# A change to a kernel

A Trainium2 kernel in raw Bass. Each change is traced through the code before it is run; then its result is given, and at the end why.

## The inputs

From the reference program:

~~~python
kernel_name = 'mk_prb_d2_jaxref_r4_1a1d88'
~~~

The reference program's inputs, by name, type and shape:

~~~text
L0_attn_x: float32 [8, 512, 256]
L0_attn_Wq: float32 [256, 256]
L0_attn_Wk: float32 [256, 256]
L0_attn_Wv: float32 [256, 256]
L0_attn_Wg: float32 [256, 256]
L0_attn_Wgt: float32 [256, 16]
L0_attn_Wo: float32 [256, 256]
L0_ffn_gate_w: float32 [256, 8]
L0_ffn_w1: float32 [8, 256, 128]
L0_ffn_w2: float32 [8, 128, 256]
L0_ffn_w3: float32 [8, 256, 128]
L1_attn_W_in: float32 [1024, 256]
L1_attn_conv_w: float32 [512, 1, 4]
L1_attn_conv_b: float32 [512]
L1_attn_W_x: float32 [33, 512]
L1_attn_W_dt: float32 [512, 1]
L1_attn_b_dt: float32 [512]
L1_attn_A_log: float32 [512, 16]
L1_attn_D_param: float32 [512]
L1_attn_W_out: float32 [256, 512]
L1_ffn_gamma_light: float32 [256]
L1_ffn_wq_light: float32 [256, 512]
L1_ffn_wkv_light: float32 [256, 1024]
L1_ffn_wo_light: float32 [512, 256]
L1_ffn_q_routing_token: float32 [256]
L1_ffn_kv_routing_token: float32 [256]
L1_ffn_gamma_heavy: float32 [256]
L1_ffn_wq_heavy: float32 [256, 512]
L1_ffn_wkv_heavy: float32 [1024, 256]
L1_ffn_wo_heavy: float32 [512, 256]
~~~

## The kernel

This version passes the check below. Parts that the changes do not touch are left out, as marked.

~~~python
from contextlib import ExitStack
import numpy as np
import concourse.bass as bass
from concourse import mybir
from concourse.alu_op_type import AluOpType as ALU
F32 = mybir.dt.float32
ACT = mybir.ActivationFunctionType
X_AXIS = mybir.AxisListType.X
P = 128
B, T, D = 8, 512, 256
NT = T // P
ND = D // P
H, HD, CH = 16, 16, 64
HG = 4
E, HID = 8, 128
EG = 2
DI, DS, CONV = 512, 16, 4
NB = DI // P
AH, DH = 8, 64
HIDA = AH * DH
NA = HIDA // P
NQ = 256
K_FETCH = NQ * 9 / 8
ROUTE_ITERS = 50
LN_EPS, RMS_EPS = 1e-5, 1e-6
LN_EXP_TABLE = 6
class Own:
    def __init__(self, eng, sem):
        self.eng, self.sem, self.n = eng, sem, 0
# ... lines 30 to 33 left out
    def need(self, n):
        self.eng.wait_ge(self.sem, n)
    def now(self, ins):
        self.need(self(ins))
# ... lines 38 to 40 left out
def mid(ap, n):
    p, a = ap.shape
    return ap.unsqueeze(1).broadcast_to([p, n, a])
def clear(nc, sems):
    nums = [s.num for s in sems.values()]
    nc.gpsimd.sem_clear(range(min(nums), max(nums) + 1))
    nc.all_engine_barrier()
def layer0(nc, x, w, scr, PB, const, load_ln_exp):
    ctx = ExitStack()
    with ctx:
        def sb(name, shape):
            return ctx.enter_context(nc.sbuf_tensor(name, [P, *shape], F32))
# ... lines 53 to 58 left out
        tri, bdmask, before = sb("tri", [CH]), sb("bdmask", [CH]), sb("before", [E, E])
        half = sb("half", [P])
        X, XN, XT = sb("X", [NT, D]), sb("XN", [NT, D]), sb("XT", [ND, T])
# ... lines 62 to 64 left out
        VG, SM = sb("VG", [NT, 2 * D]), sb("SM", [NT, H + E])
        QT, KT = sb("QT", [NT, HG, P]), sb("KT", [NT, HG, P])
# ... lines 67 to 71 left out
        ER = sb("ER", [4, NT, H])
# ... lines 73 to 75 left out
        SG, OGT = sb("SG", [NT, D]), sb("OGT", [ND, T])
        HS, HH, HT = sb("HS", [2, 4, HID]), sb("HH", [2, 4, HID]), sb("HT", [2, 4, P])
# ... lines 78 to 83 left out
        s = {n: ctx.enter_context(nc.semaphore("a_" + n)) for n in names.split()}
# ... lines 85 to 131 left out
        ident = const["ident"]
# ... lines 133 to 177 left out
                def mm(out, lhsT, rhs, start=True, stop=True):
                    return pe.matmul(out, lhsT, rhs, start=start, stop=stop)
# ... lines 180 to 405 left out
                dve.tensor_copy(XT[:, 1], PB[1][:]).then_inc(s["xT_sb"], 1)
# ... lines 407 to 540 left out
def routing(nc, scr, PB, const):
    with ExitStack() as ctx:
        def sb(name, shape):
            return ctx.enter_context(nc.sbuf_tensor(name, [P, *shape], F32))
# ... lines 545 to 547 left out
        s = {n: ctx.enter_context(nc.semaphore("r_" + n)) for n in
             "s_in const_g es_a mins_v part_v r_ps keys_v rows_ps rows_v stored".split()}
        with nc.Block() as block:
# ... lines 551 to 560 left out
            def _(pool):
                pool.memset(first[:], T / K_FETCH).then_inc(s["const_g"], 1)
                pool.memset(kinv[:], 1.0 / K_FETCH).then_inc(s["const_g"], 1)
            @block.scalar
            def _(act):
                act.wait_ge(s["s_in"], 16)
                act.activation(es[:], s0[:], ACT.Exp).then_inc(s["es_a"], 1)
# ... lines 568 to 577 left out
            def _(dve):
                dve.wait_ge(s["es_a"], 1)
                dve.wait_ge(s["const_g"], 2)
                for i in range(1, ROUTE_ITERS + 1):
# ... lines 582 to 588 left out
                    dve.wait_ge(s["mins_v"], i)
                    dve.tensor_reduce(part[:], mins[:], X_AXIS, ALU.add).then_inc(s["part_v"], 1)
                dve.wait_ge(s["rows_ps"], 1)
                dve.tensor_copy(rows[0:B * NT], PB[2][0:B * NT, 0:P]).then_inc(s["rows_v"], 1)
        clear(nc, s)
def merged(*streams):
    at = sorted((i / len(s), n, i) for n, s in enumerate(streams) for i in range(len(s)))
    return [streams[n][i] for _, n, i in at]
def layer1(nc, out, w, scr, PB, const, load_ln_exp):
    SLOTS = 3
    NSC = DS * 2
    TILES = 2 * NT
    ITEMS = 2 * NT + NT * AH
    def tile_of(m):
        return m // 2 if m < 2 * NT else NT + (m - 2 * NT) // AH
    def last_of_tile(m):
        return 0 <= m < ITEMS and (m == ITEMS - 1 or tile_of(m + 1) != tile_of(m))
    STEPS = ITEMS + 7
    ADD_DVE = 3
    def added_by_dve(n):
        return n // 2 % ADD_DVE == 0
    def adds(n, dve):
        return sum(added_by_dve(i) == dve for i in range(n))
    projections = [(kind, what, i) for kind in range(2) for what in "qkv" for i in range(4)]
    proj = [("proj", i) for i in range(len(projections))]
    EARLY = 12
    plan = merged([("scan", n) for n in range(NSC + 2)],
                  proj[EARLY:] + [("att", q) for q in range(STEPS)])
    with ExitStack() as ctx:
        def sb(name, shape):
            return ctx.enter_context(nc.sbuf_tensor(name, [P, *shape], F32))
        Win, Wx, Wout = sb("Win", [ND, 2 * DI]), sb("Wx", [NB, 2 * DS + 1]), sb("Wout", [NB, D])
        cw, cb, Wdt, bdt, Dp = sb("cw", [NB, CONV]), sb("cb", [NB]), sb("Wdt", [NB]), sb("bdt", [NB]), sb("Dp", [NB])
        A = sb("A", [NB, DS])
# ... lines 623 to 625 left out
        before = sb("before1", [T + 3 * P])
        half = sb("half1", [NT])
        X, XN = sb("X1", [NT, D]), sb("XN1", [NT, D])
        XT, XRT = sb("XT1", [ND, T]), sb("XRT", [ND, T])
        XR = sb("XR", [NT, D])
        O, OT = XR[:, 0:2].rearrange("p t d -> p (t d)"), XR[:, 2:4].rearrange("p t d -> p (t d)")
        U, SZ, DEL, DU = (sb(n, [NB, T]) for n in ("U", "SZ", "DEL", "DU"))
        YA = U
        pool_of_probs = sb("probs", [NB * (T + CONV - 1)])
        XP = pool_of_probs[:].rearrange("p (b t) -> p b t", b=NB)
        PR = pool_of_probs[:, 0:2 * T].rearrange("p (a t) -> p a t", a=2)
        PT = pool_of_probs[:, 2 * T:4 * T].rearrange("p (a t) -> p a t", a=2)
        SSM = sb("SSM", [T])
        BC, DTB = sb("BC", [SLOTS, 2, T]), sb("DTB", [T])
        DA, HB2, HC2 = sb("DA", [2, 2, T]), sb("HB", [2, 2, T]), sb("HC", [2, 2, T])
        HB = [HB2[:, 0], HB2[:, 1], XT[:]]
        HC = [HC2[:, 0], HC2[:, 1], XN[:].rearrange("p (j t) d -> p j (t d)", j=2)]
        KR, KC = sb("KR", [T]), sb("KC", [NT])
        ahead, ties, sel = sb("ahead", [NT]), sb("ties", [NT]), sb("sel", [NT])
        ssq, fx = sb("ssq1", [NT]), sb("fx", [NT])
        Q, K, V = ([sb(f"{n}{i}", [4, T]) for i in range(2)] for n in ("Qa", "Ka", "Va"))
        act_junk, KJ = sb("act_junk", [2, D]), HC2[:, 0]
        nmax, sums, rec = sb("nmax", [3, 4]), sb("sums", [TILES, AH]), sb("rec", [TILES, AH])
        names = """w_in own_v own_a own_g x_in xn_in key_in xT_ps xT_sb ssq_a ssq_v pow_g xr_v xrT_ps xrT_sb
            in_ps in_a conv_v u_a sz_a ssm_ps ssm_a ssm_st dt_in pad_g soft_a del_g du_g
            bc_in0 bc_in1 bc_in2 dA_a dbu_g scan_v hc_v skip_v add_v add_g
            pj_ps pj_a pj_v s_ps max_v exp_a pt_ps pt_a av_ps on_v ot_ps ot_a yo_ps yo_v ym_v y_ps x_v stored"""
        s = {n: ctx.enter_context(nc.semaphore("b_" + n)) for n in names.split()}
        loaded = []
        with nc.Block() as block:
# ... lines 656 to 694 left out
            def _(act):
                act.wait_ge(s["w_in"], loaded[0])
                act.activation(A[:], A[:], ACT.Exp).then_inc(s["own_a"], 1)
            @block.vector
            def _(dve):
                own = Own(dve, s["own_v"])
                dve.wait_ge(s["own_a"], 1)
                own(dve.tensor_scalar(A[:], A[:], -1.0, None, ALU.mult))
                for i in range(2):
                    for W in (Wq[i], Wk[i], Wv[i]):
                        for k in range(ND):
                            own(dve.tensor_scalar(W[:, k], W[:, k], gamma[:, i, k:k + 1], None, ALU.mult))
                own.need(own.n)
        clear(nc, s)
        ident = const["ident"]
        with nc.Fori(0, B) as b:
          with nc.Block() as block:
            @block.sync
            def _(sp):
# ... lines 714 to 716 left out
                sp.dma_start(KC[:], scr["key"][bass.ds(b, 1), :, :].rearrange("o p t -> p (o t)")) \
                  .then_inc(s["key_in"], 16)
                sp.dma_start(KR[:], scr["keyrow"][bass.ds(b, 1), :].broadcast_to([P, T])).then_inc(s["key_in"], 16)
                sp.wait_ge(s["ssm_a"], 1)
                sp.dma_start(scr["ssm"][:], SSM[0:2 * DS + 1]).then_inc(s["ssm_st"], 16)
                sp.wait_ge(s["ssm_st"], 16)
                sp.dma_start(DTB[:], scr["ssm"][0:1, :].broadcast_to([P, T])).then_inc(s["dt_in"], 16)
                for st in range(DS):
                    if st >= SLOTS:
                        sp.wait_ge(s["dbu_g"], 2 * (st - SLOTS + 1))
                        sp.wait_ge(s["hc_v"], 2 * (st - SLOTS + 1))
                    sp.dma_start(BC[:, st % SLOTS], scr["ssm"][1 + st:2 * DS + 1:DS, :].unsqueeze(0)
                                 .broadcast_to([P, 2, T])).then_inc(s[f"bc_in{st % SLOTS}"], 16)
                sp.wait_ge(s["x_v"], NT)
                sp.dma_start(out[bass.ds(b, 1), :, :].rearrange("o (t p) d -> p (o t) d", p=P), X[:]) \
                  .then_inc(s["stored"], 16)
                sp.wait_ge(s["stored"], 16)
            def bc_loaded(eng, st):
                eng.wait_ge(s[f"bc_in{st % SLOTS}"], 16 * (st // SLOTS + 1))
            def add_state(eng, n, done):
                st, g = divmod(n, 2)
                eng.wait_ge(s["hc_v"], n + 1)
                if st:
                    dve = added_by_dve(n - 2)
                    eng.wait_ge(s["add_v" if dve else "add_g"], adds(n - 1, dve))
                eng.tensor_tensor(YA[:, 2 * g:2 * g + 2], YA[:, 2 * g:2 * g + 2], HC[n % 3], ALU.add) \
                   .then_inc(s[done], 1)
            @block.gpsimd
            def _(pool):
                pool.memset(XP[:, :, 0:CONV - 1], 0.0).then_inc(s["pad_g"], 1)
                pool.wait_ge(s["ssq_v"], 1)
                pool.tensor_tensor(fx[:], ssq[:], half[:], ALU.pow).then_inc(s["pow_g"], 1)
                pool.wait_ge(s["soft_a"], NB)
                for k in range(NB):
                    pool.tensor_tensor(DEL[:, k], DEL[:, k], DU[:, k], ALU.add).then_inc(s["del_g"], 1)
                for k in range(NB):
                    pool.wait_ge(s["del_g"], k + 1)
                    pool.tensor_tensor(DU[:, k], DEL[:, k], U[:, k], ALU.mult).then_inc(s["du_g"], 1)
                pool.wait_ge(s["du_g"], NB)
                pool.wait_ge(s["skip_v"], NB)
                for n in range(NSC + 2):
                    if n < NSC:
                        st, g = divmod(n, 2)
                        bc_loaded(pool, st)
                        if n >= 3:
                            pool.wait_ge(s["hc_v"], n - 2)
                        pool.tensor_tensor(HB[n % 3], DU[:, 2 * g:2 * g + 2], mid(BC[:, st % SLOTS, 0], 2),
                                           ALU.mult).then_inc(s["dbu_g"], 1)
                    if n >= 2 and not added_by_dve(n - 2):
                        add_state(pool, n - 2, "add_g")
            @block.tensor
            def _(pe):
                def mm(out, lhsT, rhs, start=True, stop=True):
                    return pe.matmul(out, lhsT, rhs, start=start, stop=stop)
                pe.wait_ge(s["xn_in"], 16)
                for t in range(NT):
                    for k in range(ND):
                        q = pe.transpose(PB[k][:, t * P:(t + 1) * P], XN[:, t, k * P:(k + 1) * P], ident[:])
                q.then_inc(s["xT_ps"], 1)
                for n in range(2 * NB):
                    if n == 0:
                        pe.wait_ge(s["xT_sb"], 2)
                    if n >= 4:
                        pe.wait_ge(s["in_a"], n - 3)
                    for k in range(ND):
                        q = mm(PB[4 + n % 4][:], Win[:, k, n * P:(n + 1) * P], XT[:, k], k == 0, k == ND - 1)
                    q.then_inc(s["in_ps"], 1)
                for t in range(NT):
                    pe.wait_ge(s["xr_v"], t + 1)
                    for k in range(ND):
                        q = pe.transpose(PB[2 + k][:, t * P:(t + 1) * P], XR[:, t, k * P:(k + 1) * P], ident[:])
                q.then_inc(s["xrT_ps"], 1)
                pe.wait_ge(s["xrT_sb"], 2)
                def project(i):
                    kind, what, j = projections[i]
                    if i < 4:
                        pe.wait_ge(s["in_a"], 2 * NB)
                    else:
                        pe.wait_ge(s["pj_v" if i % 2 else "pj_a"], (i - 4) // 2 + 1)
                    for k in range(ND):
                        if what == "v":
                            q = mm(PB[2 + i % 4][:], XRT[:, k, j * P:(j + 1) * P], Wv[kind][:, k], k == 0, k == ND - 1)
                        else:
                            W = (Wq if what == "q" else Wk)[kind]
                            q = mm(PB[2 + i % 4][:], W[:, k, j * P:(j + 1) * P], XRT[:, k], k == 0, k == ND - 1)
                    q.then_inc(s["pj_ps"], 1)
                def attend(q):
                    m = q
                    if m < ITEMS:
                        par, bank = m % 2, PB[3 + m % 3]
                        rows = slice(DH * par, DH * (par + 1))
                        if m == 0:
                            pe.wait_ge(s["pj_a"], len(proj) // 2)
                            pe.wait_ge(s["pj_v"], len(proj) // 2)
                        if m >= 3:
                            pe.wait_ge(s["exp_a"], m - 2)
                        if m < 2 * NT:
                            cols = slice(m // 2 * P, (m // 2 + 1) * P)
                            for j in range(4):
                                i = mm(bank[:, j * P:(j + 1) * P], Q[0][rows, j, cols], K[0][rows, j, cols])
                        else:
                            t, h = divmod(m - 2 * NT, AH)
                            i = mm(bank[:], Q[1][rows, h // 2, t * P:(t + 1) * P], K[1][rows, h // 2])
                        i.then_inc(s["s_ps"], 1)
                    m = q - 2
                    if 0 <= m < ITEMS:
                        pe.wait_ge(s["exp_a"], m + 1)
                        if m >= 2:
                            pe.wait_ge(s["pt_a"], m - 1)
                        for j in range(4):
                            i = pe.transpose(PB[6 + m % 2][:, j * P:(j + 1) * P], PR[:, m % 2, j * P:(j + 1) * P],
                                             ident[:])
                        i.then_inc(s["pt_ps"], 1)
                    m = q - 3
                    if 0 <= m < ITEMS:
                        a = tile_of(m)
                        pe.wait_ge(s["pt_a"], m + 1)
                        if a >= 2 and a != tile_of(m - 1):
                            pe.wait_ge(s["on_v"], a - 1)
                        for j in range(4):
                            if m < 2 * NT:
                                h = m % 2 + 2 * j
                                i = mm(PB[1 + a % 2][:, h * DH:(h + 1) * DH], PT[:, m % 2, j * P:(j + 1) * P],
                                       V[0][:, m // 2, h * DH:(h + 1) * DH])
                            else:
                                h = (m - 2 * NT) % AH
                                i = mm(PB[1 + a % 2][:, h * DH:(h + 1) * DH], PT[:, m % 2, j * P:(j + 1) * P],
                                       V[1][:, j, h * DH:(h + 1) * DH], j == 0, j == 3)
                        i.then_inc(s["av_ps"], 1)
                    if last_of_tile(q - 5):
                        a = tile_of(q - 5)
                        pe.wait_ge(s["on_v"], a + 1)
                        if a:
                            pe.wait_ge(s["yo_v"], a)
                        for j in range(NA):
                            i = pe.transpose(PB[0][:, j * P:(j + 1) * P], O[:, j * P:(j + 1) * P], ident[:])
                        i.then_inc(s["ot_ps"], 1)
                    if last_of_tile(q - 6):
                        a = tile_of(q - 6)
                        pe.wait_ge(s["ot_a"], a + 1)
                        for j in range(NA):
                            i = mm(PB[0][:, 0:D], OT[:, j * P:(j + 1) * P], Wo[a // NT][:, j], j == 0, j == NA - 1)
                        i.then_inc(s["yo_ps"], 1)
                for i in range(6):
                    project(i)
                for k in range(NB):
                    pe.wait_ge(s["u_a"], k + 1)
                    q = mm(PB[0][0:2 * DS + 1], Wx[:, k], U[:, k], k == 0, k == NB - 1)
                q.then_inc(s["ssm_ps"], 1)
                for i in range(6, EARLY):
                    project(i)
                for what, i in plan:
                    if what == "proj":
                        project(i)
                    elif what == "att":
                        if i == 0:
                            pe.wait_ge(s["ssm_a"], 1)
                        attend(i)
                pe.wait_ge(s["ym_v"], NB)
                pe.wait_ge(s["yo_v"], TILES)
                for t in range(NT):
                    for k in range(NB):
                        q = mm(PB[t][:, 0:D], DU[:, k, t * P:(t + 1) * P], Wout[:, k], k == 0, k == NB - 1)
                    q.then_inc(s["y_ps"], 1)
            @block.scalar
            def _(act):
                own = Own(act, s["own_a"])
                def project(i):
                    if i % 2:
                        return
                    kind, what, j = projections[i]
                    act.wait_ge(s["pj_ps"], i + 1)
                    dst = {"q": Q, "k": K, "v": V}[what][kind]
                    act.activation(dst[:, j], PB[2 + i % 4][:], ACT.Copy, scale=DH ** -0.5 if what == "q" else 1.0) \
                        .then_inc(s["pj_a"], 1)
                act.wait_ge(s["xT_ps"], 1)
                act.activation(XT[:, 0], PB[0][:], ACT.Copy).then_inc(s["xT_sb"], 1)
                act.wait_ge(s["xn_in"], 16)
                for t in range(NT):
                    if t >= 2:
                        act.wait_ge(s["ssq_a"], t - 1)
                    act.activation(act_junk[:, t % 2], XN[:, t], ACT.Square, accum_out=ssq[:, t:t + 1]) \
                        .then_inc(s["ssq_a"], 1)
                for k in range(NB):
                    act.wait_ge(s["in_ps"], k + 1)
                    act.activation(XP[:, k, CONV - 1:], PB[4 + k][:], ACT.Copy)
                    act.activation(DEL[:, k], PB[4 + k][:], ACT.Identity, bias=cb[:, k:k + 1],
                                   scale=cw[:, k, CONV - 1:CONV]).then_inc(s["in_a"], 1)
                act.wait_ge(s["xrT_ps"], 1)
                act.activation(XRT[:, 0], PB[2][:], ACT.Copy).then_inc(s["xrT_sb"], 1)
                for k in range(NB):
                    act.wait_ge(s["in_ps"], NB + k + 1)
                    act.activation(SZ[:, k], PB[4 + k][:], ACT.Silu).then_inc(s["in_a"], 1)
                for k in range(NB):
                    act.wait_ge(s["conv_v"], k + 1)
                    act.activation(U[:, k], DEL[:, k], ACT.Silu).then_inc(s["u_a"], 1)
                load_ln_exp(act)
                project(0)
                project(2)
                project(4)
                act.wait_ge(s["ssm_ps"], 1)
                act.activation(SSM[0:2 * DS + 1], PB[0][0:2 * DS + 1], ACT.Copy).then_inc(s["ssm_a"], 1)
                for i in range(6, EARLY, 2):
                    project(i)
                act.wait_ge(s["dt_in"], 16)
                act.wait_ge(s["u_a"], NB)
                for k in range(NB):
                    own(act.activation(DEL[:, k], DTB[:], ACT.Abs, bias=bdt[:, k:k + 1], scale=Wdt[:, k:k + 1]))
                    own(act.activation(DU[:, k], DTB[:], ACT.Relu, bias=bdt[:, k:k + 1], scale=Wdt[:, k:k + 1]))
                own.need(own.n)
                own.now(act.activation(DEL[:], DEL[:], ACT.Exp, scale=-1.0))
                for k in range(NB):
                    act.activation(DEL[:, k], DEL[:, k], ACT.Ln, bias=1.0).then_inc(s["soft_a"], 1)
                def decay(n):
                    st, g = divmod(n, 2)
                    if n == 0:
                        act.wait_ge(s["du_g"], NB)
                    if n >= 2:
                        act.wait_ge(s["scan_v"], n - 1)
                    for j in range(2):
                        q = act.activation(DA[:, n % 2, j, 1:], DEL[:, 2 * g + j, 1:], ACT.Exp,
                                           scale=A[:, 2 * g + j, st:st + 1])
                    q.then_inc(s["dA_a"], 1)
                def attend(q):
                    m = q - 1
                    if 0 <= m < ITEMS:
                        act.wait_ge(s["max_v"], m + 1)
                        if m >= 2:
                            act.wait_ge(s["pt_ps"], m - 1)
                        par, bank, a = m % 2, PB[3 + m % 3], tile_of(m)
                        if m < 2 * NT:
                            for j in range(4):
                                i = act.activation(PR[:, par, j * P:(j + 1) * P], bank[:, j * P:(j + 1) * P],
                                                   ACT.Exp, bias=nmax[:, m % 3, j:j + 1],
                                                   accum_out=sums[:, a, par + 2 * j:par + 2 * j + 1])
                        else:
                            h = (m - 2 * NT) % AH
                            i = act.activation(PR[:, par], bank[:], ACT.Exp, bias=nmax[:, m % 3, 0:1],
                                               accum_out=sums[:, a, h:h + 1])
                        i.then_inc(s["exp_a"], 1)
                    m = q - 2
                    if 0 <= m < ITEMS:
                        act.wait_ge(s["pt_ps"], m + 1)
                        if m >= 2:
                            act.wait_ge(s["av_ps"], m - 1)
                        act.activation(PT[:, m % 2], PB[6 + m % 2][:], ACT.Copy).then_inc(s["pt_a"], 1)
                    if last_of_tile(q - 5):
                        act.wait_ge(s["ot_ps"], tile_of(q - 5) + 1)
                        act.activation(OT, PB[0][:], ACT.Copy).then_inc(s["ot_a"], 1)
                for what, i in plan:
                    if what == "proj":
# ... lines 968 to 973 left out
            def _(dve):
                own = Own(dve, s["own_v"])
                dve.wait_ge(s["xT_ps"], 1)
                dve.tensor_copy(XT[:, 1], PB[1][:]).then_inc(s["xT_sb"], 1)
                dve.wait_ge(s["ssq_a"], NT)
                dve.tensor_scalar(ssq[:], ssq[:], 1e-24, None, ALU.max).then_inc(s["ssq_v"], 1)
                dve.wait_ge(s["pow_g"], 1)
                dve.wait_ge(s["xn_in"], 16)
                for t in range(NT):
                    dve.tensor_scalar(XR[:, t], XN[:, t], fx[:, t:t + 1], D ** 0.5, ALU.mult, ALU.mult) \
                        .then_inc(s["xr_v"], 1)
                dve.wait_ge(s["xrT_ps"], 1)
                dve.tensor_copy(XRT[:, 1], PB[3][:]).then_inc(s["xrT_sb"], 1)
                dve.wait_ge(s["pad_g"], 1)
                dve.wait_ge(s["in_a"], NB)
                for c in range(CONV - 1):
                    for k in range(NB):
                        i = dve.scalar_tensor_tensor(out=DEL[:, k], in0=XP[:, k, c:c + T], scalar=cw[:, k, c:c + 1],
                                                     in1=DEL[:, k], op0=ALU.mult, op1=ALU.add)
                        if c == CONV - 2:
                            i.then_inc(s["conv_v"], 1)
                        else:
                            own(i)
                    if c < CONV - 2:
                        own.need(own.n)
                def project(i):
                    if i % 2 == 0:
                        return
                    kind, what, j = projections[i]
                    dve.wait_ge(s["pj_ps"], i + 1)
                    dst = {"q": Q, "k": K, "v": V}[what][kind]
                    if what == "q":
                        q = dve.tensor_scalar(dst[:, j], PB[2 + i % 4][:], DH ** -0.5, None, ALU.mult)
                    else:
                        q = dve.tensor_copy(dst[:, j], PB[2 + i % 4][:])
                    q.then_inc(s["pj_v"], 1)
                for i in range(1, 6, 2):
                    project(i)
                dve.wait_ge(s["key_in"], 32)
                for t in range(NT):
                    own.need(own.n)
                    own(dve.tensor_scalar(KJ[:, 0], KR[:], KC[:, t:t + 1], None, ALU.is_gt, ALU.add,
                                          accum_out=ahead[:, t:t + 1]))
                    own(dve.scalar_tensor_tensor(out=KJ[:, 1], in0=KR[:], scalar=KC[:, t:t + 1],
                                                 in1=before[:, (3 - t) * P:(3 - t) * P + T],
                                                 op0=ALU.is_equal, op1=ALU.mult, accum_out=ties[:, t:t + 1]))
                own.need(own.n)
                own.now(dve.tensor_tensor(ahead[:], ahead[:], ties[:], ALU.add))
                own(dve.tensor_scalar(sel[:], ahead[:], NQ - 0.5, None, ALU.is_lt))
                sel_ready = own.n
                dve.wait_ge(s["x_in"], 16)
                for i in range(7, EARLY, 2):
                    project(i)
                dve.wait_ge(s["du_g"], NB)
                dve.wait_ge(s["ssm_ps"], 1)
                for k in range(NB):
                    dve.tensor_scalar(YA[:, k], U[:, k], Dp[:, k:k + 1], None, ALU.mult).then_inc(s["skip_v"], 1)
                def gate():
                    dve.wait_ge(s["add_v"], adds(NSC, True))
                    dve.wait_ge(s["add_g"], adds(NSC, False))
                    for k in range(NB):
                        dve.tensor_tensor(DU[:, k], YA[:, k], SZ[:, k], ALU.mult).then_inc(s["ym_v"], 1)
                def scan(n):
                    dve.wait_ge(s["dA_a"], n + 1)
                    dve.wait_ge(s["dbu_g"], n + 1)
                    h = HB[n % 3].rearrange("p j t -> p (j t)")
                    dve.tensor_tensor_scan(h, DA[:, n % 2].rearrange("p j t -> p (j t)"), h, 0.0,
                                           ALU.mult, ALU.add).then_inc(s["scan_v"], 1)
                def times_c(n):
                    st = n // 2
# ... lines 1044 to 1051 left out
                def attend(q):
                    m = q
                    if m < ITEMS:
                        dve.wait_ge(s["s_ps"], m + 1)
                        if m >= 3:
                            dve.wait_ge(s["exp_a"], m - 2)
                        if m < 2 * NT:
                            i = dve.tensor_reduce(nmax[:, m % 3], PB[3 + m % 3][:].rearrange("p (j i) -> p j i", j=4),
                                                  X_AXIS, ALU.max, negate=True)
                        else:
                            i = dve.tensor_reduce(nmax[:, m % 3, 0:1], PB[3 + m % 3][:], X_AXIS, ALU.max, negate=True)
                        i.then_inc(s["max_v"], 1)
                    m = q - 4
                    if last_of_tile(m):
                        a = tile_of(m)
                        own.now(dve.reciprocal(rec[:, a], sums[:, a]))
                        if a >= NT:
                            own.now(dve.tensor_scalar(rec[:, a], rec[:, a], sel[:, a - NT:a - NT + 1], None, ALU.mult))
                        dve.wait_ge(s["av_ps"], m + 1)
                        if a:
                            dve.wait_ge(s["ot_ps"], a)
                        dve.tensor_tensor(O.rearrange("p (h d) -> p h d", h=AH),
                                          PB[1 + a % 2][:].rearrange("p (h d) -> p h d", h=AH), bc(rec[:, a], DH),
                                          ALU.mult).then_inc(s["on_v"], 1)
                    if last_of_tile(q - 6):
                        a = tile_of(q - 6)
                        dve.wait_ge(s["yo_ps"], a + 1)
                        if a >= NT:
                            dve.wait_ge(s["yo_v"], a - NT + 1)
                        dve.tensor_tensor(X[:, a % NT], X[:, a % NT], PB[0][:, 0:D], ALU.add).then_inc(s["yo_v"], 1)
                for what, i in plan:
                    if what == "proj":
                        project(i)
                    elif what == "att":
                        attend(i)
                    else:
                        if i < NSC:
                            scan(i)
                        if 0 <= i - 1 < NSC:
                            times_c(i - 1)
                        if 0 <= i - 2 < NSC and added_by_dve(i - 2):
                            add_state(dve, i - 2, "add_v")
                        if i == NSC + 1:
                            gate()
                dve.wait_ge(s["yo_v"], TILES)
                for t in range(NT):
                    dve.wait_ge(s["y_ps"], t + 1)
                    dve.tensor_tensor(X[:, t], X[:, t], PB[t][:, 0:D], ALU.add).then_inc(s["x_v"], 1)
          clear(nc, s)
def build(nc, out, w):
    x = w["L0_attn_x"]
    scr = {
        "x1": nc.dram_tensor("x1_scratch", [B, T, D], F32).ap(),
        "xn2": nc.dram_tensor("xn2_scratch", [B, T, D], F32).ap(),
        "s": nc.dram_tensor("s_scratch", [B, P, NT], F32).ap(),
        "key": nc.dram_tensor("key_scratch", [B, P, NT], F32).ap(),
        "keyrow": nc.dram_tensor("keyrow_scratch", [B, T], F32).ap(),
        "ssm": nc.dram_tensor("ssm_scratch", [2 * DS + 1, T], F32).ap(),
    }
    def load_ln_exp(act):
        act.add_instruction(mybir.InstLoadActFuncSet(name=nc.get_next_instruction_name(), act_func_set_id=LN_EXP_TABLE,
                                                     ins=[], outs=[]))
    with ExitStack() as ctx:
        PB = [ctx.enter_context(nc.psum_tensor(f"bank{i}", [P, 512], F32)) for i in range(8)]
        ident = ctx.enter_context(nc.sbuf_tensor("ident", [P, P], F32))
        made = ctx.enter_context(nc.semaphore("ident_made"))
        with nc.Block() as block:
            @block.gpsimd
            def _(pool):
                pool.memset(ident[:], 0.0).then_inc(made, 1)
                pool.wait_ge(made, 1)
                pool.affine_select(out=ident[:], in_=ident[:], compare_op=ALU.not_equal, fill=1.0, base=0,
                                   pattern=[[-1, P]], channel_multiplier=1).then_inc(made, 1)
                pool.wait_ge(made, 2)
# ... lines 1126 to 1129 left out
_INS = ["L0_attn_x", "L0_attn_Wq", "L0_attn_Wk", "L0_attn_Wv", "L0_attn_Wg", "L0_attn_Wgt", "L0_attn_Wo",
# ... lines 1131 to 1135 left out
_TRANSPOSED = ("L1_attn_W_in", "L1_attn_W_x", "L1_attn_W_out", "L1_ffn_wkv_heavy")
_COLUMNS = ("L1_attn_conv_b", "L1_attn_W_dt", "L1_attn_b_dt", "L1_attn_D_param", "L1_ffn_gamma_light",
            "L1_ffn_gamma_heavy")
def kernel(**inputs):
# ... lines 1140 to 1143 left out
    for name in _INS:
# ... lines 1145 to 1148 left out
        w[name] = nc.dram_tensor(f"in_{name}", a.shape, mybir.dt.from_np(a.dtype), kind="ExternalInput").ap()
    out = nc.dram_tensor("out", (B, T, D), F32, kind="ExternalOutput").ap()
# ... lines 1151 to 1154 left out
~~~

## The check

Each version is built for the chip and then run in the instruction-level simulator with its race detector on. The run must end, and the outputs must be finite and agree with the reference within bounds. A version can fail by a data race, a semaphore race, a deadlock, NaN or inf, wrong values, a read of memory that it has not written, or a refusal by the build. The simulator fills memory that was never written with NaN and refuses most reads of bytes that still belong to an earlier tile.

## Change 1, to the kernel above

~~~diff
--- before.py
+++ after.py
@@ -604,16 +604,18 @@
     def last_of_tile(m):
         return 0 <= m < ITEMS and (m == ITEMS - 1 or tile_of(m + 1) != tile_of(m))
     STEPS = ITEMS + 7
-    ADD_DVE = 3
+    ADD_DVE = 2
+    def out_bank(t):
+        return 3 + (ITEMS - 3 + t // 2) % 3
     def added_by_dve(n):
         return n // 2 % ADD_DVE == 0
     def adds(n, dve):
         return sum(added_by_dve(i) == dve for i in range(n))
     projections = [(kind, what, i) for kind in range(2) for what in "qkv" for i in range(4)]
     proj = [("proj", i) for i in range(len(projections))]
-    EARLY = 12
-    plan = merged([("scan", n) for n in range(NSC + 2)],
-                  proj[EARLY:] + [("att", q) for q in range(STEPS)])
+    LATE = 9
+    others = proj + [("att", q) for q in range(STEPS)]
+    plan = merged([("scan", n) for n in range(NSC + 2)], others[:-LATE]) + others[-LATE:]
     with ExitStack() as ctx:
         def sb(name, shape):
             return ctx.enter_context(nc.sbuf_tensor(name, [P, *shape], F32))
@@ -636,7 +638,8 @@
         PR = pool_of_probs[:, 0:2 * T].rearrange("p (a t) -> p a t", a=2)
         PT = pool_of_probs[:, 2 * T:4 * T].rearrange("p (a t) -> p a t", a=2)
         SSM = sb("SSM", [T])
-        BC, DTB = sb("BC", [SLOTS, 2, T]), sb("DTB", [T])
+        BC = sb("BC", [SLOTS, 2, T])
+        Wxdt = sb("Wxdt", [NB, P])
         DA, HB2, HC2 = sb("DA", [2, 2, T]), sb("HB", [2, 2, T]), sb("HC", [2, 2, T])
         HB = [HB2[:, 0], HB2[:, 1], XT[:]]
         HC = [HC2[:, 0], HC2[:, 1], XN[:].rearrange("p (j t) d -> p j (t d)", j=2)]
@@ -647,7 +650,7 @@
         act_junk, KJ = sb("act_junk", [2, D]), HC2[:, 0]
         nmax, sums, rec = sb("nmax", [3, 4]), sb("sums", [TILES, AH]), sb("rec", [TILES, AH])
         names = """w_in own_v own_a own_g x_in xn_in key_in xT_ps xT_sb ssq_a ssq_v pow_g xr_v xrT_ps xrT_sb
-            in_ps in_a conv_v u_a sz_a ssm_ps ssm_a ssm_st dt_in pad_g soft_a del_g du_g
+            in_ps in_a conv_v u_a ssm_ps ssm_a ssm_st dt_ps z_v abs_a pad_g soft_a del_v du_v wout_v
             bc_in0 bc_in1 bc_in2 dA_a dbu_g scan_v hc_v skip_v add_v add_g
             pj_ps pj_a pj_v s_ps max_v exp_a pt_ps pt_a av_ps on_v ot_ps ot_a yo_ps yo_v ym_v y_ps x_v stored"""
         s = {n: ctx.enter_context(nc.semaphore("b_" + n)) for n in names.split()}
@@ -700,6 +703,8 @@
                 own = Own(dve, s["own_v"])
                 dve.wait_ge(s["own_a"], 1)
                 own(dve.tensor_scalar(A[:], A[:], -1.0, None, ALU.mult))
+                for k in range(NB):
+                    own(dve.tensor_copy(Wxdt[:, k], Wx[:, k, 0:1].broadcast_to([P, P])))
                 for i in range(2):
                     for W in (Wq[i], Wk[i], Wv[i]):
                         for k in range(ND):
@@ -720,17 +725,20 @@
                 sp.wait_ge(s["ssm_a"], 1)
                 sp.dma_start(scr["ssm"][:], SSM[0:2 * DS + 1]).then_inc(s["ssm_st"], 16)
                 sp.wait_ge(s["ssm_st"], 16)
-                sp.dma_start(DTB[:], scr["ssm"][0:1, :].broadcast_to([P, T])).then_inc(s["dt_in"], 16)
                 for st in range(DS):
                     if st >= SLOTS:
                         sp.wait_ge(s["dbu_g"], 2 * (st - SLOTS + 1))
                         sp.wait_ge(s["hc_v"], 2 * (st - SLOTS + 1))
                     sp.dma_start(BC[:, st % SLOTS], scr["ssm"][1 + st:2 * DS + 1:DS, :].unsqueeze(0)
                                  .broadcast_to([P, 2, T])).then_inc(s[f"bc_in{st % SLOTS}"], 16)
-                sp.wait_ge(s["x_v"], NT)
-                sp.dma_start(out[bass.ds(b, 1), :, :].rearrange("o (t p) d -> p (o t) d", p=P), X[:]) \
-                  .then_inc(s["stored"], 16)
-                sp.wait_ge(s["stored"], 16)
+                for t in range(NT):
+                    if t < NT - 1:
+                        sp.wait_ge(s["wout_v"], t + 1)
+                    else:
+                        sp.wait_ge(s["x_v"], 1)
+                    sp.dma_start(out[bass.ds(b, 1), t * P:(t + 1) * P, :].rearrange("o p d -> p (o d)"), X[:, t]) \
+                      .then_inc(s["stored"], 16)
+                sp.wait_ge(s["stored"], 16 * NT)
             def bc_loaded(eng, st):
                 eng.wait_ge(s[f"bc_in{st % SLOTS}"], 16 * (st // SLOTS + 1))
             def add_state(eng, n, done):
@@ -746,22 +754,18 @@
                 pool.memset(XP[:, :, 0:CONV - 1], 0.0).then_inc(s["pad_g"], 1)
                 pool.wait_ge(s["ssq_v"], 1)
                 pool.tensor_tensor(fx[:], ssq[:], half[:], ALU.pow).then_inc(s["pow_g"], 1)
-                pool.wait_ge(s["soft_a"], NB)
-                for k in range(NB):
-                    pool.tensor_tensor(DEL[:, k], DEL[:, k], DU[:, k], ALU.add).then_inc(s["del_g"], 1)
-                for k in range(NB):
-                    pool.wait_ge(s["del_g"], k + 1)
-                    pool.tensor_tensor(DU[:, k], DEL[:, k], U[:, k], ALU.mult).then_inc(s["du_g"], 1)
-                pool.wait_ge(s["du_g"], NB)
-                pool.wait_ge(s["skip_v"], NB)
                 for n in range(NSC + 2):
                     if n < NSC:
                         st, g = divmod(n, 2)
                         bc_loaded(pool, st)
+                        if n < 2:
+                            pool.wait_ge(s["du_v"], 2 * n + 2)
                         if n >= 3:
                             pool.wait_ge(s["hc_v"], n - 2)
                         pool.tensor_tensor(HB[n % 3], DU[:, 2 * g:2 * g + 2], mid(BC[:, st % SLOTS, 0], 2),
                                            ALU.mult).then_inc(s["dbu_g"], 1)
+                    if n == 2:
+                        pool.wait_ge(s["skip_v"], NB)
                     if n >= 2 and not added_by_dve(n - 2):
                         add_state(pool, n - 2, "add_g")
             @block.tensor
@@ -773,19 +777,27 @@
                     for k in range(ND):
                         q = pe.transpose(PB[k][:, t * P:(t + 1) * P], XN[:, t, k * P:(k + 1) * P], ident[:])
                 q.then_inc(s["xT_ps"], 1)
+                pe.wait_ge(s["xT_sb"], 2)
                 for n in range(2 * NB):
-                    if n == 0:
-                        pe.wait_ge(s["xT_sb"], 2)
-                    if n >= 4:
+                    if n == NB:
+                        for t in range(NT):
+                            pe.wait_ge(s["xr_v"], t + 1)
+                            for k in range(ND):
+                                q = pe.transpose(PB[2 + k][:, t * P:(t + 1) * P], XR[:, t, k * P:(k + 1) * P],
+                                                 ident[:])
+                        q.then_inc(s["xrT_ps"], 1)
+                    if n >= NB:
                         pe.wait_ge(s["in_a"], n - 3)
                     for k in range(ND):
                         q = mm(PB[4 + n % 4][:], Win[:, k, n * P:(n + 1) * P], XT[:, k], k == 0, k == ND - 1)
                     q.then_inc(s["in_ps"], 1)
-                for t in range(NT):
-                    pe.wait_ge(s["xr_v"], t + 1)
-                    for k in range(ND):
-                        q = pe.transpose(PB[2 + k][:, t * P:(t + 1) * P], XR[:, t, k * P:(k + 1) * P], ident[:])
-                q.then_inc(s["xrT_ps"], 1)
+                for k in range(NB):
+                    pe.wait_ge(s["u_a"], k + 1)
+                    q = mm(PB[1][0:2 * DS + 1], Wx[:, k], U[:, k], k == 0, k == NB - 1)
+                q.then_inc(s["ssm_ps"], 1)
+                for k in range(NB):
+                    q = mm(PB[0][:], Wxdt[:, k], U[:, k], k == 0, k == NB - 1)
+                q.then_inc(s["dt_ps"], 1)
                 pe.wait_ge(s["xrT_sb"], 2)
                 def project(i):
                     kind, what, j = projections[i]
@@ -857,27 +869,25 @@
                         for j in range(NA):
                             i = mm(PB[0][:, 0:D], OT[:, j * P:(j + 1) * P], Wo[a // NT][:, j], j == 0, j == NA - 1)
                         i.then_inc(s["yo_ps"], 1)
-                for i in range(6):
-                    project(i)
-                for k in range(NB):
-                    pe.wait_ge(s["u_a"], k + 1)
-                    q = mm(PB[0][0:2 * DS + 1], Wx[:, k], U[:, k], k == 0, k == NB - 1)
-                q.then_inc(s["ssm_ps"], 1)
-                for i in range(6, EARLY):
-                    project(i)
+                def scan_out(t):
+                    if t == 0:
+                        pe.wait_ge(s["ym_v"], NB)
+                    pe.wait_ge(s["exp_a"], ITEMS - 2 + t // 2)
+                    for k in range(NB):
+                        q = mm(PB[out_bank(t)][:, t % 2 * D:(t % 2 + 1) * D], DU[:, k, t * P:(t + 1) * P], Wout[:, k],
+                               k == 0, k == NB - 1)
+                    q.then_inc(s["y_ps"], 1)
                 for what, i in plan:
                     if what == "proj":
                         project(i)
                     elif what == "att":
                         if i == 0:
                             pe.wait_ge(s["ssm_a"], 1)
+                            pe.wait_ge(s["z_v"], NB)
                         attend(i)
-                pe.wait_ge(s["ym_v"], NB)
-                pe.wait_ge(s["yo_v"], TILES)
-                for t in range(NT):
-                    for k in range(NB):
-                        q = mm(PB[t][:, 0:D], DU[:, k, t * P:(t + 1) * P], Wout[:, k], k == 0, k == NB - 1)
-                    q.then_inc(s["y_ps"], 1)
+                        if i in (ITEMS, ITEMS + 1):
+                            scan_out(2 * (i - ITEMS))
+                            scan_out(2 * (i - ITEMS) + 1)
             @block.scalar
             def _(act):
                 own = Own(act, s["own_a"])
@@ -889,48 +899,42 @@
                     dst = {"q": Q, "k": K, "v": V}[what][kind]
                     act.activation(dst[:, j], PB[2 + i % 4][:], ACT.Copy, scale=DH ** -0.5 if what == "q" else 1.0) \
                         .then_inc(s["pj_a"], 1)
-                act.wait_ge(s["xT_ps"], 1)
-                act.activation(XT[:, 0], PB[0][:], ACT.Copy).then_inc(s["xT_sb"], 1)
                 act.wait_ge(s["xn_in"], 16)
                 for t in range(NT):
                     if t >= 2:
                         act.wait_ge(s["ssq_a"], t - 1)
                     act.activation(act_junk[:, t % 2], XN[:, t], ACT.Square, accum_out=ssq[:, t:t + 1]) \
                         .then_inc(s["ssq_a"], 1)
+                act.wait_ge(s["xT_ps"], 1)
+                act.activation(XT[:, 0], PB[0][:], ACT.Copy).then_inc(s["xT_sb"], 1)
                 for k in range(NB):
                     act.wait_ge(s["in_ps"], k + 1)
                     act.activation(XP[:, k, CONV - 1:], PB[4 + k][:], ACT.Copy)
                     act.activation(DEL[:, k], PB[4 + k][:], ACT.Identity, bias=cb[:, k:k + 1],
                                    scale=cw[:, k, CONV - 1:CONV]).then_inc(s["in_a"], 1)
                 act.wait_ge(s["xrT_ps"], 1)
-                act.activation(XRT[:, 0], PB[2][:], ACT.Copy).then_inc(s["xrT_sb"], 1)
+                for k in range(ND):
+                    act.activation(XRT[:, k], PB[2 + k][:], ACT.Copy).then_inc(s["xrT_sb"], 1)
+                for k in range(NB):
+                    act.wait_ge(s["conv_v"], k + 1)
+                    act.activation(U[:, k], DEL[:, k], ACT.Silu).then_inc(s["u_a"], 1)
                 for k in range(NB):
                     act.wait_ge(s["in_ps"], NB + k + 1)
                     act.activation(SZ[:, k], PB[4 + k][:], ACT.Silu).then_inc(s["in_a"], 1)
-                for k in range(NB):
-                    act.wait_ge(s["conv_v"], k + 1)
-                    act.activation(U[:, k], DEL[:, k], ACT.Silu).then_inc(s["u_a"], 1)
                 load_ln_exp(act)
-                project(0)
-                project(2)
-                project(4)
                 act.wait_ge(s["ssm_ps"], 1)
-                act.activation(SSM[0:2 * DS + 1], PB[0][0:2 * DS + 1], ACT.Copy).then_inc(s["ssm_a"], 1)
-                for i in range(6, EARLY, 2):
-                    project(i)
-                act.wait_ge(s["dt_in"], 16)
+                act.activation(SSM[0:2 * DS + 1], PB[1][0:2 * DS + 1], ACT.Copy).then_inc(s["ssm_a"], 1)
                 act.wait_ge(s["u_a"], NB)
-                for k in range(NB):
-                    own(act.activation(DEL[:, k], DTB[:], ACT.Abs, bias=bdt[:, k:k + 1], scale=Wdt[:, k:k + 1]))
-                    own(act.activation(DU[:, k], DTB[:], ACT.Relu, bias=bdt[:, k:k + 1], scale=Wdt[:, k:k + 1]))
-                own.need(own.n)
-                own.now(act.activation(DEL[:], DEL[:], ACT.Exp, scale=-1.0))
-                for k in range(NB):
-                    act.activation(DEL[:, k], DEL[:, k], ACT.Ln, bias=1.0).then_inc(s["soft_a"], 1)
+                for g in range(NB // 2):
+                    act.wait_ge(s["z_v"], 2 * g + 2)
+                    e = DEL[:, 2 * g:2 * g + 2]
+                    own.now(act.activation(e, DU[:, 2 * g:2 * g + 2], ACT.Abs))
+                    own.now(act.activation(e, e, ACT.Exp, scale=-1.0))
+                    act.activation(e, e, ACT.Ln, bias=1.0).then_inc(s["soft_a"], 1)
                 def decay(n):
                     st, g = divmod(n, 2)
-                    if n == 0:
-                        act.wait_ge(s["du_g"], NB)
+                    if n < 2:
+                        act.wait_ge(s["del_v"], 2 * n + 2)
                     if n >= 2:
                         act.wait_ge(s["scan_v"], n - 1)
                     for j in range(2):
@@ -978,24 +982,47 @@
                 dve.wait_ge(s["ssq_a"], NT)
                 dve.tensor_scalar(ssq[:], ssq[:], 1e-24, None, ALU.max).then_inc(s["ssq_v"], 1)
                 dve.wait_ge(s["pow_g"], 1)
+                dve.wait_ge(s["x_in"], 16)
                 dve.wait_ge(s["xn_in"], 16)
                 for t in range(NT):
                     dve.tensor_scalar(XR[:, t], XN[:, t], fx[:, t:t + 1], D ** 0.5, ALU.mult, ALU.mult) \
                         .then_inc(s["xr_v"], 1)
-                dve.wait_ge(s["xrT_ps"], 1)
-                dve.tensor_copy(XRT[:, 1], PB[3][:]).then_inc(s["xrT_sb"], 1)
                 dve.wait_ge(s["pad_g"], 1)
-                dve.wait_ge(s["in_a"], NB)
-                for c in range(CONV - 1):
-                    for k in range(NB):
+                for k in range(NB):
+                    dve.wait_ge(s["in_a"], k + 1)
+                    for c in range(CONV - 1):
                         i = dve.scalar_tensor_tensor(out=DEL[:, k], in0=XP[:, k, c:c + T], scalar=cw[:, k, c:c + 1],
                                                      in1=DEL[:, k], op0=ALU.mult, op1=ALU.add)
                         if c == CONV - 2:
                             i.then_inc(s["conv_v"], 1)
                         else:
-                            own(i)
-                    if c < CONV - 2:
-                        own.need(own.n)
+                            own.now(i)
+                dve.wait_ge(s["key_in"], 32)
+                for t in range(NT):
+                    own.need(own.n)
+                    own(dve.tensor_scalar(KJ[:, 0], KR[:], KC[:, t:t + 1], None, ALU.is_gt, ALU.add,
+                                          accum_out=ahead[:, t:t + 1]))
+                    own(dve.scalar_tensor_tensor(out=KJ[:, 1], in0=KR[:], scalar=KC[:, t:t + 1],
+                                                 in1=before[:, (3 - t) * P:(3 - t) * P + T],
+                                                 op0=ALU.is_equal, op1=ALU.mult, accum_out=ties[:, t:t + 1]))
+                own.need(own.n)
+                own.now(dve.tensor_tensor(ahead[:], ahead[:], ties[:], ALU.add))
+                own.now(dve.tensor_scalar(sel[:], ahead[:], NQ - 0.5, None, ALU.is_lt))
+                dve.wait_ge(s["dt_ps"], 1)
+                for k in range(NB):
+                    dve.tensor_scalar(DU[:, k], PB[0][:], Wdt[:, k:k + 1], bdt[:, k:k + 1], ALU.mult, ALU.add) \
+                        .then_inc(s["z_v"], 1)
+                for g in range(NB // 2):
+                    dve.wait_ge(s["soft_a"], g + 1)
+                    pair = slice(2 * g, 2 * g + 2)
+                    dve.scalar_tensor_tensor(out=DEL[:, pair], in0=DU[:, pair], scalar=0.0, in1=DEL[:, pair],
+                                             op0=ALU.max, op1=ALU.add).then_inc(s["del_v"], 2)
+                    dve.wait_ge(s["del_v"], 2 * g + 2)
+                    dve.tensor_tensor(DU[:, pair], DEL[:, pair], U[:, pair], ALU.mult).then_inc(s["du_v"], 2)
+                dve.wait_ge(s["du_v"], NB)
+                for k in range(NB):
+                    dve.tensor_scalar(YA[:, k], U[:, k], Dp[:, k:k + 1], None, ALU.mult).then_inc(s["skip_v"], 1)
+                dve.wait_ge(s["skip_v"], NB)
                 def project(i):
                     if i % 2 == 0:
                         return
@@ -1007,32 +1034,17 @@
                     else:
                         q = dve.tensor_copy(dst[:, j], PB[2 + i % 4][:])
                     q.then_inc(s["pj_v"], 1)
-                for i in range(1, 6, 2):
-                    project(i)
-                dve.wait_ge(s["key_in"], 32)
-                for t in range(NT):
-                    own.need(own.n)
-                    own(dve.tensor_scalar(KJ[:, 0], KR[:], KC[:, t:t + 1], None, ALU.is_gt, ALU.add,
-                                          accum_out=ahead[:, t:t + 1]))
-                    own(dve.scalar_tensor_tensor(out=KJ[:, 1], in0=KR[:], scalar=KC[:, t:t + 1],
-                                                 in1=before[:, (3 - t) * P:(3 - t) * P + T],
-                                                 op0=ALU.is_equal, op1=ALU.mult, accum_out=ties[:, t:t + 1]))
-                own.need(own.n)
-                own.now(dve.tensor_tensor(ahead[:], ahead[:], ties[:], ALU.add))
-                own(dve.tensor_scalar(sel[:], ahead[:], NQ - 0.5, None, ALU.is_lt))
-                sel_ready = own.n
-                dve.wait_ge(s["x_in"], 16)
-                for i in range(7, EARLY, 2):
-                    project(i)
-                dve.wait_ge(s["du_g"], NB)
-                dve.wait_ge(s["ssm_ps"], 1)
-                for k in range(NB):
-                    dve.tensor_scalar(YA[:, k], U[:, k], Dp[:, k:k + 1], None, ALU.mult).then_inc(s["skip_v"], 1)
                 def gate():
                     dve.wait_ge(s["add_v"], adds(NSC, True))
                     dve.wait_ge(s["add_g"], adds(NSC, False))
                     for k in range(NB):
                         dve.tensor_tensor(DU[:, k], YA[:, k], SZ[:, k], ALU.mult).then_inc(s["ym_v"], 1)
+                def scan_out():
+                    dve.wait_ge(s["yo_v"], TILES - 1)
+                    for t in range(NT):
+                        dve.wait_ge(s["y_ps"], t // 2 * 2 + 2)
+                        i = dve.tensor_tensor(X[:, t], X[:, t], PB[out_bank(t)][:, t % 2 * D:(t % 2 + 1) * D], ALU.add)
+                        i.then_inc(s["wout_v"], 1)
                 def scan(n):
                     dve.wait_ge(s["dA_a"], n + 1)
                     dve.wait_ge(s["dbu_g"], n + 1)
@@ -1064,6 +1076,7 @@
                     m = q - 4
                     if last_of_tile(m):
                         a = tile_of(m)
+                        dve.wait_ge(s["exp_a"], m + 1)
                         own.now(dve.reciprocal(rec[:, a], sums[:, a]))
                         if a >= NT:
                             own.now(dve.tensor_scalar(rec[:, a], rec[:, a], sel[:, a - NT:a - NT + 1], None, ALU.mult))
@@ -1076,14 +1089,19 @@
                     if last_of_tile(q - 6):
                         a = tile_of(q - 6)
                         dve.wait_ge(s["yo_ps"], a + 1)
-                        if a >= NT:
+                        if a == TILES - 1:
+                            dve.wait_ge(s["wout_v"], NT)
+                        elif a >= NT:
                             dve.wait_ge(s["yo_v"], a - NT + 1)
-                        dve.tensor_tensor(X[:, a % NT], X[:, a % NT], PB[0][:, 0:D], ALU.add).then_inc(s["yo_v"], 1)
+                        i = dve.tensor_tensor(X[:, a % NT], X[:, a % NT], PB[0][:, 0:D], ALU.add)
+                        i.then_inc(s["x_v" if a == TILES - 1 else "yo_v"], 1)
                 for what, i in plan:
                     if what == "proj":
                         project(i)
                     elif what == "att":
                         attend(i)
+                        if i == ITEMS + 3:
+                            scan_out()
                     else:
                         if i < NSC:
                             scan(i)
@@ -1093,10 +1111,6 @@
                             add_state(dve, i - 2, "add_v")
                         if i == NSC + 1:
                             gate()
-                dve.wait_ge(s["yo_v"], TILES)
-                for t in range(NT):
-                    dve.wait_ge(s["y_ps"], t + 1)
-                    dve.tensor_tensor(X[:, t], X[:, t], PB[t][:, 0:D], ALU.add).then_inc(s["x_v"], 1)
           clear(nc, s)
 def build(nc, out, w):
     x = w["L0_attn_x"]
~~~

### Trace

1. Hunks in order.
- Constants: `ADD_DVE` 3→2, new `out_bank`, all 24 projections go into `plan`, and the last 9 items run unmerged.
- SBUF: `DTB` goes, `Wxdt` comes.
- Semaphores: `sz_a dt_in del_g du_g` go; `dt_ps z_v abs_a del_v du_v wout_v` come.
- Prelude: DVE fills `Wxdt`.
- SP: the DTB load goes; the store splits into four.
- Pool: the softplus sum and DU product go; new `du_v` waits, and the `skip_v` wait moves to n==2.
- PE: xrT transposes move to n==NB; ssm goes to PB[1], dt to PB[0]; `scan_out` in banks 4 and 5.
- ACT: squares move first, both XRT copies, softplus in pairs.
- DVE: conv per block, key ranking early, z/DEL/DU work, `scan_out`, new waits in `attend`.

2. Space. DTB was 512·4 = 2048 bytes per partition; Wxdt is 4·128·4 = 2048. No growth. Two more semaphores (6 added, 4 removed); the list has about 60 names, under 256. `abs_a` is never used; harmless.

3. Wxdt's first write. `own(dve.tensor_copy(Wxdt[:, k], Wx[:, k, 0:1].broadcast_to([P, P])))` follows `own_a`>=1, which ACT signals after `w_in` >= `loaded[0]`. How many loads `loaded[0]` counts is left out. The closing `own.need(own.n)` covers the copies before `clear`. Column 0 was the dt row before (`scr["ssm"][0:1]`), so PB[0] receives dt replicated over 128 partitions, 512 columns, one bank.

4. Are PB[0] and PB[1] free for dt and ssm? The xT transposes filled them; ACT and DVE copied them out with `xT_sb`, and PE waits for 2 before the input matmuls. Afterwards ACT reads PB[1] (`ssm_a`) and DVE reads PB[0] (`z_v`). Next PE writes: PB[1] for tile 0, PB[0] for O transposes, both after att 0's `ssm_a`>=1 and `z_v`>=NB. Projections use 2..5 only. Closed by those two waits.

5. Banks 2 and 3. Transposes at n==4 wait `xr_v` 1..4. ACT copies both, +1 each, so `xrT_sb` reaches 2 from ACT alone; PE waits for 2 before `project(0)`. Banks 4..7: n=4 waits `in_a`>=1, n=7 waits >=4; projections 0..3 wait `in_a`>=8. No overlap remains.

6. Does the new startup order cycle? ACT: squares, XT copy, in_a 1..4, `xrT_ps`, conv_v, u, SZ. DVE: XT copy, `ssq_a`, `pow_g`, xr, conv. PE: four input groups, xr_v, transposes, four groups, `u_a`. PE needs xr from DVE, which needs the xT transposes, the loads, the squares and Pool's pow; ACT's conv wait needs DVE, which needs in_a 1..4, already issued. SZ after U needs in_ps 5..8, which PE sends before waiting on `u_a`. No cycle.

7. Conv per block. DVE at k waits `in_a`>=k+1; that increment is on the DEL activation after the XP copy, and the ScalarE queue is strict FIFO. Each block of XP is 515 wide, so c..c+512 with c≤2 stays inside. Each dependent step uses `own.now(i)`, and the last raises `conv_v`. U is read from finished DEL.

8. Softplus. DVE writes DU = PB[0]·Wdt+bdt, z_v 1..4. ACT g=0 waits 2, g=1 waits 4; it overwrites DEL after `u_a`>=NB, with Abs and Exp under `own.now`, and Ln raises `soft_a`. DVE waits g+1, forms max(DU,0)+DEL, adds 2 to `del_v`, waits 2g+2, writes DU, adds 2 to `du_v`. This is relu(z)+ln(1+exp(-|z|)), then times U: the old values. Could a compute increment of 2 be refused? The Trainium skill's overview gives compute semaphores as increments of 1; no printed text forbids a step of 2, and all thresholds (2, 4) are consistent. Some doubt remains there.

9. Consumers. `decay(0)` waits del_v 2 and `decay(1)` 4; later trips follow in order. Pool n=0 waits du_v 2, n=1 waits 4. Pool n=2 writes HB[2]=XT: PE's reads finished before in_ps 8, which ACT waited for before soft_a, which precedes du_v. The chain closes.

10. YA = U in place. Readers of U: PE Wx and Wxdt matmuls (`dt_ps` waited; ssm precedes on PE) and the DU product (`du_v`>=NB waited). DVE waits skip_v 4; Pool waits it at n==2. Pool's first add is n=4, state 2 (st=1), which waits `add_v` through adds(1,True)=1. Sound.

11. ADD_DVE=2: even st on DVE, odd on Pool, 16 each; gate waits 16 and 16. Cycle? DVE trip i needs Pool's HB i; Pool before it adds i-3 at most, needing hc_v i-2, made in DVE trip i-2. DVE's add i-2 needs Pool's i-4, made in Pool trip i-2. Each dependence points backwards. `times_c` is partly left out, so its wait for a free HC slot is not checked.

12. Plan. ITEMS=40, STEPS=47; others=71; merged 34 scans with 62, then att 38..46. `gate` at scan 33 precedes att 38 on DVE. Scan 0 comes before proj 0, and needs only del_v, du_v and the BC load, none from a projection. PE proj 4 waits pj_a 1, raised after ACT's scan 0. No stall.

13. Output banks. out_bank(0,1)=3+37%3=4; out_bank(2,3)=3+38%3=5. Items 37 and 38 own those banks last; PE waits exp_a 38 and 39, which follow DVE's max by `max_v`. Item 39 uses bank 3. The two groups in one bank run one after the other on disjoint columns; the second's start clears bits, not data, as the Trainium skill's PSUM page states. DVE waits y_ps 2, then 4, so it reads a bank only when both groups are done.

14. The tail. Tile 6 ends at m=31, added at att 37; tile 7 ends at 39: O at att 43, transposes 44, projection and add 45. DVE `scan_out` at 43 comes after on_v 8, waiting yo_v 7 and y_ps 4 (PE att 41). At att 45 a==7 waits wout_v 4, adds into X[:,3], raises x_v. PE's largest yo_v wait is 7. The count meets every wait.

15. Stores. SP waits wout_v 1, 2, 3 for X[:,0..2], which no later instruction writes, and x_v 1 for X[:,3]. Total `stored` 64 is the only threshold, so shared increments are harmless. The AP `o p d -> p (o d)` matches X[:, t], shape [128,256].

16. Removed waits. DVE no longer waits `xrT_ps`, yet later writes O into XR: av_ps comes from PE long after its transposes. `sel_ready` disappears; sel now completes under `own.now`, and the printed attend does not name it. KJ in HC2 stays on DVE behind own waits. The new exp_a wait before the reciprocal orders sums.

17. Forecast: no fault follows from the printed lines. The riskiest new access is PE writing scan output into attention banks 4 and 5, closed by `pe.wait_ge(s["exp_a"], ITEMS - 2 + t // 2)`. Doubt rests on the unseen `times_c` and on the increments of 2. A pass is expected.

Verdict before the run: it passes the check (chance of passing: 85 in 100).

### Result

The version passed the check.

## Why change 1 passed

A near version read memory that it had not written, or went out of bounds:

~~~text
RuntimeError: Attempt to read data for sbuf tensor sums (id: 131) accessed memory that's partially uninitialized
~~~

From that version to this one:

~~~diff
--- before.py
+++ after.py
@@ -1077,4 +1077,5 @@
                     if last_of_tile(m):
                         a = tile_of(m)
+                        dve.wait_ge(s["exp_a"], m + 1)
                         own.now(dve.reciprocal(rec[:, a], sums[:, a]))
                         if a >= NT:
~~~

The weak point is the denominator of the last tile. ACT writes `sums[:, a, h:h + 1]` with the Exp of item m, and DVE reads `sums[:, a]` in `attend(m + 4)`.

For tiles 0 to 6 the top of DVE's `attend(q)` already waits `exp_a` >= q-2 = m+2. That block is guarded by `if m < ITEMS`, so at q=43, where tile 7 ends (m=39), it is skipped. DVE's last such wait is at q=39, `exp_a` >= 37, which leaves items 37, 38 and 39 (heads 5, 6, 7) unordered. Trips 40 to 42 give DVE nothing to do, and the `av_ps` wait stands after the reciprocal.

`dve.wait_ge(s["exp_a"], m + 1)`, here 40, closes this. The near version lacks only that line and stops on `sums` being "partially uninitialized", as unwritten heads of a row would be. The message names no instruction, so the last tile's reciprocal is the likely reader. The rule is the code's own waits; the read of unwritten bytes is the message's.

The kernel before the change lacked the line too. Its merged plan put scan 31 between att 41 and att 42, so DVE's wait `dA_a` >= 32 likely followed ACT's last Exp; ACT's plan loop is left out. With `others[-LATE:]`, every scan precedes att 38.

The trace in hindsight. The forecast was right. Step 16 touched the deciding line with "The new exp_a wait before the reciprocal orders sums", but did not show why tile 7 alone needs it, and step 17 ranked banks 4 and 5 as riskier. The pass settles, for the checker, the doubt of step 8 about compute increments of 2 and the doubt of step 11 about `times_c`; neither is settled for the chip. Step 12's claim about ACT's scan 0 rested on ACT's left-out plan loop, and step 3 left `loaded[0]` open.

To carry over. When the tail of a software-pipelined plan is taken out of its interleaving, check each read in the drain trips for a wait of its own: a wait under `if m < ITEMS` does not reach the last tile, and one made by a neighbouring scan no longer covers it.
